# Correlation convolution, multi-head self-attention and feed-forward stages over a batch of images

A Trainium2 kernel in raw Bass, and a series of changes to it. Each change is traced through the code, then its result is given.

The kernel runs three stages over a batch of images, each with one instruction stream per engine and semaphores as the only ordering between engines. In `attention_stage` each image has 24 units, eight for each of three groups of four heads. In a unit the Tensor engine issues eight score matmuls into the `st` banks, ScalarE turns them into exponentials in `ex`, and GpSimd adds the two halves of each `ex` tile into `pair`. One unit later `weigh` accumulates the weighted values into `pv`, and two units later `sum_up` accumulates the softmax denominators into `sm`. Every four units form a group: ScalarE moves `pv` out to `pvs`, the Vector engine inverts `sm` into `inv` with `invert_sum`, and `attended` multiplies the two.

## The inputs

The reference program's inputs, by name, type and shape:

~~~text
x: float32 [8, 384, 32, 32]
L0_conv_conv_w: float32 [384, 412]
L0_conv_conv_b: float32 [384]
L1_attn_Wq: float32 [384, 384]
L1_attn_Wk: float32 [384, 384]
L1_attn_Wv: float32 [384, 384]
L1_attn_Wo: float32 [384, 384]
L1_attn_bo: float32 [384]
L1_ffn_in_weight: float32 [1536, 384]
L1_ffn_in_bias: float32 [1536]
L1_ffn_out_weight: float32 [1536, 384]
~~~

## The kernel

This version passes the check below. Parts that the changes do not touch are left out, as marked.

~~~python
from contextlib import ExitStack
import concourse.bass as bass
from concourse import mybir
F32 = mybir.dt.float32
F16 = mybir.dt.float16
ALU = mybir.AluOpType
ACT = mybir.ActivationFunctionType
AX_X = mybir.AxisListType.X
C = 384
NPIX = 1024
P = 128
KC = C // P
ROW = 32
BANK = 512
HALVES = NPIX // BANK
WSCALE = 256.0
PARTS = [(0, 0), (0, 1), (1, 0)]
def wait(eng, sem, value):
    if isinstance(value, int) and value <= 0:
        return
    eng.wait_ge(sem, value)
def wait_both(eng, first, second):
    ready = [(s, v if isinstance(v, int) else eng.to_reg(v)) for s, v in (first, second)]
    for s, v in ready:
        wait(eng, s, v)
class Names:
    def __init__(self, nc, ctx, prefix):
        self.nc, self.ctx, self.prefix = nc, ctx, prefix
    def sb(self, name, shape, dt=F32):
        return self.ctx.enter_context(self.nc.sbuf_tensor(f"{self.prefix}_{name}", shape, dt))
    def ps(self, name, shape, dt=F32):
        return self.ctx.enter_context(self.nc.psum_tensor(f"{self.prefix}_{name}", shape, dt))
    def sem(self, name):
        return self.ctx.enter_context(self.nc.semaphore(f"{self.prefix}_{name}"))
def image_tile(dram, image, lo=0, n=NPIX):
    return dram[bass.ds(image, 1), :, lo:lo + n].rearrange("a (k p) n -> p (a k) n", p=P)
K7 = 7
PAD = K7 // 2
REFERENCE_SHIFTS = ([(i - PAD, i - PAD) for i in range(K7)] + [(i - PAD, 0) for i in range(K7)]
                    + [(i - PAD, PAD - i) for i in range(K7)] + [(0, i - PAD) for i in range(K7)])
KINDS = 3
def forward_column(kind, dr):
    return kind + 1 if dr == 0 else (kind - 1) * dr
FORWARD = [(dr, forward_column(kind, dr)) for dr in range(PAD + 1) for kind in range(KINDS)]
NF = len(FORWARD)
SELF = REFERENCE_SHIFTS.count((0, 0))
CORR_ROWS = FORWARD + [(0, 0)] * SELF + [(-r, -c) for r, c in FORWARD]
NC = len(CORR_ROWS)
BACK = NF + SELF
CB = 32
def conv_stage(nc, x_in, w_main, w_corr, group_mean, masks, selectors, corr_start, out, n_images):
    EPS = 1e-5
    NORM_EPS = 1e-12
    WINDOW = (PAD + 1) * ROW
    PADDED = NPIX + PAD * ROW
    EV = KC * HALVES
    SETUP = 9
    CONSTANTS = 16 * 5
    ctx = ExitStack()
    with ctx:
        N = Names(nc, ctx, "a")
        stage_w = N.sb("stage_w", [P, KC * C])
        stage_c = N.sb("stage_c", [NC + 1, C])
        wm = [N.sb(f"wm{s}", [P, KC, C], F16) for s in range(2)]
        wc = N.sb("wc", [3 * CB, C], F16)
        gmean = N.sb("gmean", [P, KC * KC, P])
        mask = N.sb("mask", [P, KINDS + 1, ROW])
        sel = N.sb("sel", [P, KINDS + 1, BACK])
        ones = N.sb("ones", [P, P])
# ... lines 70 to 73 left out
        gm = N.sb("gm", [P, KC])
        dm = N.sb("dm", [P, KC])
        ev = N.sb("ev", [P, KC])
        rs = N.sb("rs", [P, KC])
        f = [N.sb(f"f{p}", [P, KC, NPIX]) for p in range(2)]
        sq = N.sb("sq", [P, KC, NPIX])
        sqs = N.sb("sqs", [P, NPIX])
        fs = [[N.sb(f"fs{p}{s}", [P, KC, NPIX], F16) for s in range(2)] for p in range(2)]
        nrm = N.sb("nrm", [P, NPIX])
        fn = [N.sb(f"fn{s}", [P, KC, PADDED], F16) for s in range(2)]
        picked = N.sb("picked", [P, KINDS + 1, NPIX])
        cs = [N.sb(f"cs{p}", [3 * CB, NPIX], F16) for p in range(2)]
        ob = [N.sb(f"ob{p}", [P, KC, NPIX]) for p in range(2)]
        stat = N.ps("stat", [P, NPIX])
        gram = N.ps("gram", [P, NPIX])
        corr = N.ps("corr", [P, NPIX])
        conv = [N.ps(f"conv{k}", [P, BANK]) for k in range(2)]
        w_loaded = N.sem("w_loaded")
        c_loaded = N.sem("c_loaded")
# ... lines 93 to 122 left out
        def real(i):
            return not isinstance(i, int) or 0 <= i < n_images
        def half(h):
            return slice(h * BANK, (h + 1) * BANK)
        def steps(eng, step):
# ... lines 128 to 134 left out
        def dmas(i, p, n=1):
            return 16 * n * ((i - p) // 2 + 1) if isinstance(i, int) else 8 * n * (i - p + 2)
        @block.sync
        def _(sp):
            def load(i, p):
                sp.dma_start(x[p][:, :, :], image_tile(x_in, i)).then_inc(x_loaded[p], 16)
# ... lines 141 to 174 left out
        def _(pe):
            def average(dst, column, source, done):
                for j in range(KC):
                    near = [k for k in range(KC) if abs(j - k) <= 1]
# ... lines 179 to 253 left out
        def _(dve):
# ... lines 255 to 260 left out
            def weights():
                dve.wait_ge(w_loaded, 32)
                dve.wait_ge(set_up, 4)
                h, l = (v[:, :, :].rearrange("p k n -> p (k n)") for v in wm)
                nc.vector.tensor_scalar(h, stage_w[:, :], WSCALE, None, ALU.mult).then_inc(set_up, 1)
                nc.vector.tensor_scalar(wc[0:NC + 1, :], stage_c[:, :], WSCALE, None, ALU.mult
                                        ).then_inc(set_up, 1)
# ... lines 268 to 274 left out
            def keep_shifts(i, h):
                dve.wait_ge(gram_ready, 2 * i + 1 + h)
                for kind in range(KINDS + 1):
                    last = nc.vector.tensor_tensor(
                        picked[:, kind, half(h)].rearrange("p (r c) -> p r c", c=ROW),
                        gram[:, half(h)].rearrange("p (r c) -> p r c", c=ROW),
                        mask[:, kind, None, :].broadcast_to([P, BANK // ROW, ROW]), ALU.mult)
                last.then_inc(masked, 1)
            def invert_norms(i, h):
                dve.wait_ge(norm_ready, 2 * i + 1 + h)
                nc.vector.tensor_scalar(nrm[:, half(h)], nrm[:, half(h)], NORM_EPS, None, ALU.max
                                        ).then_inc(clamped, 1)
                dve.wait_ge(clamped, 4 * i + 2 * h + 1)
                nc.vector.reciprocal(nrm[:, half(h)], nrm[:, half(h)]).then_inc(clamped, 1)
            def unit_features(i, p, n):
                if n < KC:
                    dve.wait_ge(clamped, 4 * i + 4)
                    nc.vector.tensor_tensor(sq[:, n, :], f[p][:, n, :], nrm[:, :], ALU.mult
                                            ).then_inc(fn_ready, 1)
                else:
                    k = n - KC
                    dve.wait_ge(fn_ready, KC * i + k + 1)
                    dve.wait_ge(fnhi_ready, KC * i + k + 1)
                    nc.vector.tensor_tensor(fn[1][:, k, 0:NPIX], sq[:, k, :], fn[0][:, k, 0:NPIX],
                                            ALU.subtract).then_inc(fnlo_ready, 1)
            def evict(i, p, n):
# ... lines 301 to 303 left out
                dve.wait_ge(conv_ready, EV * i + n + 1)
                nc.vector.scalar_tensor_tensor(ob[p][:, j, half(h)], conv[n % 2][:, :], 1.0 / WSCALE,
                                               ob[p][:, j, half(h)], ALU.mult, ALU.add
                                               ).then_inc(evicted, 1)
# ... lines 308 to 316 left out
            def within_groups(i):
# ... lines 318 to 324 left out
                dve.wait_ge(spread, 3 * i + 2)
                nc.vector.tensor_tensor(ev[:, :], ev[:, :], mv[:, :, 1], ALU.add).then_inc(spread, 1)
            def features(i, p):
                dve.wait_ge(gstd_ready, i + 1)
                nc.vector.reciprocal(rs[:, :], rs[:, :]).then_inc(ginv_ready, 1)
                dve.wait_ge(ginv_ready, i + 1)
                wait(dve, flo_ready, KC * (i - 1))
# ... lines 332 to 406 left out
        @block.gpsimd
        def _(pool):
            def step(s, p):
                q = 1 - p
                if real(s + 2):
                    pool.wait_ge(squared, KC * (s + 2) + 2)
                    wait(pool, ssq_ready, 2 * (s + 2))
                    nc.gpsimd.tensor_tensor(sqs[:, :], sq[:, 0, :], sq[:, 1, :], ALU.add
                                            ).then_inc(folded, 1)
                    pool.wait_ge(folded, 2 * (s + 2) + 1)
                    pool.wait_ge(squared, KC * (s + 3))
                    nc.gpsimd.tensor_tensor(sqs[:, :], sqs[:, :], sq[:, 2, :], ALU.add
                                            ).then_inc(folded, 1)
                if real(s + 1):
                    for k in range(KC):
                        pool.wait_ge(fhi_ready, KC * (s + 1) + k + 1)
                        nc.gpsimd.tensor_tensor(fs[q][1][:, k, :], f[q][:, k, :], fs[q][0][:, k, :],
                                                ALU.subtract).then_inc(flo_ready, 1)
# ... lines 425 to 454 left out
def attention_stage(nc, x_in, w_q, w_k, w_v, w_o, b_o, identity, out, n_images):
    HEAD = 32
    HG = P // HEAD
    GROUPS = KC
    STEPS = HG
    SCORES = 2 * STEPS
    NST = 3
    UNITS = 8
    IU = UNITS * GROUPS
    TILES = NPIX // P
    ITEMS = HG * TILES * HALVES
    MAXROW = 3 * HEAD
    SCALE = HEAD ** -0.5
    EPS = 1e-5
    QUARTER = BANK // 4
    NQKV = 6 * GROUPS
    FIRST = 6
    STACKED = 16 * (6 * HG + 1)
    ctx = ExitStack()
    with ctx:
        N = Names(nc, ctx, "b")
        ws = [[N.sb(f"w{n}{s}", [P, KC, C], F16) for s in range(2)] for n in "qkvo"]
        bo = N.sb("bo", [P, KC])
        ident = N.sb("ident", [P, P])
# ... lines 479 to 489 left out
        vstaged = N.sb("vstaged", [P, TILES, P])
        qst = [N.sb(f"qst{g}", [P, HG, NPIX], F16) for g in range(GROUPS)]
        kst = [N.sb(f"kst{g}", [P, HG, NPIX], F16) for g in range(GROUPS)]
        v = [N.sb(f"v{g}", [P, TILES, P]) for g in range(GROUPS)]
        mxp = [N.sb(f"mxp{e}", [P, TILES, HALVES]) for e in range(2)]
        nm = [N.sb(f"nm{e}", [P, TILES]) for e in range(2)]
        mr = [N.sb(f"mr{e}", [TILES, P], F16) for e in range(2)]
        ex = [N.sb(f"ex{k}", [P, NPIX]) for k in range(2 * HG)]
        pair = [N.sb(f"pair{k}", [P, BANK]) for k in range(2 * HG)]
        pvs = N.sb("pvs", [P, BANK])
        inv = N.sb("inv", [P, BANK])
        ao = [N.sb(f"ao{s}", [P, KC, NPIX], F16) for s in range(2)]
        ot = N.sb("ot", [P, BANK])
        xr = N.sb("xr", [P, KC, NPIX])
        room = [t[:, :, :].rearrange("p k n -> p (k n)") for t in (xr, ao[0], ao[1])]
        room = [room[0]] + [t.bitcast(F32) for t in room[1:]]
        stage_w = [room[0][:, 0:KC * C], room[0][:, KC * C:2 * KC * C], room[1][:, 0:KC * C],
                   room[2][:, 0:KC * C]]
        st = [N.ps(f"st{e}", [P, BANK]) for e in range(NST)]
        mx = [N.ps(f"mx{e}", [P, BANK]) for e in range(2)]
        pj = N.ps("pj", [P, BANK])
        pv = N.ps("pv", [P, BANK])
        sm = N.ps("sm", [P, BANK])
        w_loaded = [N.sem(f"w_loaded{n}") for n in "qkvo"]
        w_high = N.sem("w_high")
# ... lines 515 to 535 left out
        mx_ready = N.sem("mx_ready")
        mx_taken = N.sem("mx_taken")
        combined = N.sem("combined")
        turned = N.sem("turned")
        row_ready = N.sem("row_ready")
        row_loaded = [N.sem(f"row_loaded{h}") for h in range(HG)]
        st_ready = N.sem("st_ready")
        exp_ready = N.sem("exp_ready")
        pair_ready = N.sem("pair_ready")
        pv_ready = N.sem("pv_ready")
        sum_ready = N.sem("sum_ready")
        pv_moved = N.sem("pv_moved")
        sum_inverted = N.sem("sum_inverted")
        att_ready = N.sem("att_ready")
        ahi_ready = N.sem("ahi_ready")
        alo_ready = N.sem("alo_ready")
        o_ready = N.sem("o_ready")
        o_moved = N.sem("o_moved")
        o_added = N.sem("o_added")
# ... lines 555 to 574 left out
        def in_prologue(m):
            return isinstance(m, int) and m == 0
        def bank_of(m, i):
            return sm if in_prologue(m) and i % 2 else pj
        def prologue_items(i):
            first, each = 14, 6
            if i < first:
                return range(0)
            return range((i - first) * each, (i - first + 1) * each if i < NQKV - 1 else ITEMS)
        def turn_of(b, u):
            return HG * (GROUPS * b + u // UNITS + 1) + (u % UNITS) // 2 - 1
        @block.sync
        def _(sp):
            def load_x(m):
                wait(sp, zlo_ready, 2 * m)
                sp.dma_start(xl[:, :, :], image_tile(x_in, m)).then_inc(x_loaded, 16)
            def load_r(b):
                wait(sp, stored, 16 * b)
                sp.dma_start(xr[:, :, :], image_tile(x_in, b)).then_inc(r_loaded, 16)
            def stack(m, g):
# ... lines 595 to 597 left out
                else:
                    wait_both(sp, (lo_staged, 12 * m + 4 * g + 4), (v_staged, 6 * m + 2 * g + 2))
                wait(sp, pv_ready, 2 * (IU * (m - 1) + UNITS * (g + 1)))
                for dst, part, (a, b, c) in ((qst, 0, (0, 1, 0)), (kst, 1, (0, 0, 1))):
                    for r, s in enumerate((a, b, c)):
# ... lines 603 to 609 left out
            def load_row(turn, g, h):
                sp.wait_ge(row_ready, turn + 1)
                sp.dma_start(qst[g][MAXROW:MAXROW + 1, h, :], mr[h % 2][:, :]).then_inc(row_loaded[h], 16)
            def prologue():
                load_x(0)
                for n, w in enumerate((w_q, w_k, w_v, w_o)):
                    sp.dma_start(stage_w[n].rearrange("p (k n) -> p k n", k=KC),
                                 w.rearrange("(k p) n -> p k n", p=P)).then_inc(w_loaded[n], 16)
                sp.dma_start(ident[:, :], identity).then_inc(c_loaded, 16)
                sp.dma_start(bo[:, :], b_o).then_inc(c_loaded, 16)
                stack(0, 0)
                stack(0, 1)
                sp.wait_ge(w_low, 4)
                load_r(0)
                load_x(1)
                stack(0, 2)
                for h in range(HG - 1):
                    load_row(h, 0, h)
            def unit(b, u, qkv=True, maxima=True):
                g, w = u // UNITS, u % UNITS
                if w == 0:
# ... lines 631 to 639 left out
            def epilogue(b):
                sp.wait_ge(o_added, 6 * (b + 1))
                sp.dma_start(image_tile(out, b), xr[:, :, :]).then_inc(stored, 16)
                sp.wait_ge(stored, 16 * (b + 1))
# ... lines 644 to 668 left out
        def _(pe):
            free = {id(pj): None, id(sm): None}
            def take(bank, done, count):
                if free[id(bank)]:
                    wait(pe, *free[id(bank)])
                free[id(bank)] = (done, count)
            def mean(m, h):
                take(bank_of(m, h), centred, KC * (2 * m + h + 1))
                pe.wait_ge(x_folded, 4 * m + 2 * h + 2)
                nc.tensor.matmul(bank_of(m, h)[:, :], mean_w[:, :], xs[h][:, :], start=True, stop=True
                                 ).then_inc(mean_ready, 1)
            def var(m, h):
                take(bank_of(m, h), std_ready, 2 * m + h + 1)
                pe.wait_ge(sq_folded, 4 * m + 2 * h + 2)
                nc.tensor.matmul(bank_of(m, h)[:, :], mean_w[:, :], xs[h][:, :], start=True, stop=True
                                 ).then_inc(var_ready, 1)
# ... lines 685 to 717 left out
            def out_project(b, i):
                h, j = i // KC, i % KC
                take(pj, o_moved, 6 * b + i + 1)
                pe.wait_ge(ahi_ready, 6 * b + 4 + h + 1)
                pe.wait_ge(alo_ready, 6 * b + 4 + h + 1)
                for n in range(9):
                    (a, c), k = PARTS[n // KC], n % KC
                    last = nc.tensor.matmul(pj[:, :], ws[3][a][:, k, j * P:(j + 1) * P],
                                            ao[c][:, k, h * BANK:(h + 1) * BANK],
                                            start=n == 0, stop=n == 8)
                last.then_inc(o_ready, 1)
            def scores(b, u, s):
                g, w = u // UNITS, u % UNITS
                half, kp = w // 4, w % 4
                if w == 0:
                    pe.wait_ge(row_loaded[s], 16 * (GROUPS * b + g + 1))
                for e in range(2):
                    kt = 2 * kp + e
                    n = 2 * s + e
                    wait(pe, exp_ready, SCORES * (IU * b + u) + n + 1 - NST)
                    nc.tensor.matmul(st[(SCORES * u + n) % NST][:, :],
                                     kst[g][0:MAXROW + 1, s, kt * P:(kt + 1) * P],
                                     qst[g][0:MAXROW + 1, s, half * BANK:(half + 1) * BANK],
                                     start=True, stop=True).then_inc(st_ready, 1)
            def max_scores(group, m, g, item):
                h, t, half = item // (2 * TILES), item // 2 % TILES, item % 2
                wait(pe, mx_taken, ITEMS * group + item - 1)
                if item % (2 * TILES) == 1:
                    wait(pe, row_ready, HG * group + h)
                if item == 0:
                    pe.wait_ge(stacked[g], STACKED * (m + 1))
# ... lines 749 to 751 left out
            def turn(number, parity):
                pe.wait_ge(combined, number + 1)
                nc.tensor.transpose(mx[1][0:TILES, 0:P], nm[parity][:, :], ident[:, :]).then_inc(turned, 1)
            def weigh(b, u, e):
                g, w = u // UNITS, u % UNITS
                unit_no = IU * b + u
                kt = 2 * (w % 4) + e
                if e == 0:
                    pe.wait_ge(exp_ready, SCORES * (unit_no + 1))
                    if w % 4 == 0:
                        wait(pe, pv_moved, 6 * b + u // 4)
                        if w == 0:
                            pe.wait_ge(stacked[g], STACKED * (b + 1))
                for h in range(HG):
                    last = nc.tensor.matmul(pv[h * HEAD:(h + 1) * HEAD, :],
                                            v[g][:, kt, h * HEAD:(h + 1) * HEAD],
                                            ex[u % 2 * HG + h][:, e * BANK:(e + 1) * BANK],
                                            start=kt == 0, stop=kt == TILES - 1,
                                            tile_position=(0, h * HEAD))
                last.then_inc(pv_ready, 1)
            def sum_up(b, u):
                w = u % UNITS
                pe.wait_ge(pair_ready, STEPS * (IU * b + u + 1))
                if w % 4 == 0:
                    wait(pe, sum_inverted, 4 * (6 * b + u // 4))
                for h in range(HG):
                    last = nc.tensor.matmul(sm[h * HEAD:(h + 1) * HEAD, :], ones[:, :],
                                            pair[u % 2 * HG + h][:, :], start=w % 4 == 0,
                                            stop=w % 4 == 3, tile_position=(0, h * HEAD))
                last.then_inc(sum_ready, 1)
            def prologue():
                pe.wait_ge(const_set, 1)
                for h in range(HALVES):
                    mean(0, h)
                for h in range(HALVES):
                    var(0, h)
                for i in range(NQKV):
                    project(0, i)
                    project_part(0, i, 0, 9)
                    for item in prologue_items(i):
                        if item == 0:
                            pe.wait_ge(c_loaded, 32)
                        max_scores(0, 0, 0, item)
                        h = item // (2 * TILES)
                        if item % (2 * TILES) == 2 * TILES - 1 and h < HG - 1:
                            turn(h, h % 2)
                for h in range(HALVES):
                    mean(1, h)
                pe.wait_ge(row_of_ones, 3)
            def unit(b, u, out_proj=True, norm=True, qkv=True, maxima=True, load=False):
                g, w = u // UNITS, u % UNITS
                group = GROUPS * b + g + 1
                image = b + 1 if g == GROUPS - 1 else b
                lag = (b, u - 1) if u else (b - 1, IU - 1)
                before = (b, u - 2) if u > 1 else (b - 1, IU + u - 2)
                lagging = not (isinstance(b, int) and b == 0 and u == 0)
                summing = not (isinstance(b, int) and b == 0 and u < 2)
                if u == FIRST and qkv:
                    free[id(pj)] = (std_ready, 2 * b + 4)
                def maximum(s, e):
                    if maxima:
                        max_scores(group, image, (g + 1) % GROUPS, 8 * w + 2 * s + e)
                scores(b, u, 0)
                if u >= FIRST and qkv:
                    project(b + 1, u - FIRST)
                    project_part(b + 1, u - FIRST, 0, 5)
                if u < FIRST and out_proj:
                    out_project(b - 1, u)
                maximum(0, 0)
                if u >= FIRST and qkv:
                    project_part(b + 1, u - FIRST, 5, 9)
                if w == 0 or w % 2 == 0 and maxima:
                    turn(turn_of(b, u), turn_of(0, u) % 2)
                scores(b, u, 1)
                maximum(0, 1)
                maximum(1, 0)
                if summing:
                    sum_up(*before)
                if lagging:
                    weigh(*lag, 0)
                    weigh(*lag, 1)
                scores(b, u, 2)
                maximum(1, 1)
                maximum(2, 0)
                if norm and u in (1, 2):
                    var(b + 1, u - 1)
                if load and u in (21, 23):
                    mean(b + 2, u // 2 - 10)
                scores(b, u, 3)
                maximum(2, 1)
                maximum(3, 0)
                maximum(3, 1)
            def epilogue(b):
                weigh(b, IU - 1, 0)
                weigh(b, IU - 1, 1)
                sum_up(b, IU - 2)
                sum_up(b, IU - 1)
                for i in range(6):
                    out_project(b, i)
            schedule(nc.tensor, prologue, unit, epilogue)
        @block.vector
        def _(dve):
            def centre(m, h, k):
                at = slice(h * BANK, (h + 1) * BANK)
                dve.wait_ge(mean_ready, 2 * m + h + 1)
                nc.vector.tensor_tensor(xl[:, k, at], xl[:, k, at], bank_of(m, h)[:, :],
                                        ALU.subtract).then_inc(centred, 1)
            def invert_std(m, h, quarter):
                at = slice(quarter * QUARTER, (quarter + 1) * QUARTER)
                dve.wait_ge(std_ready, 2 * m + h + 1)
                nc.vector.reciprocal(std[h][:, at], std[h][:, at]).then_inc(inv_ready, 1)
            def normalise(m, h, k):
                at = slice(h * BANK, (h + 1) * BANK)
# ... lines 865 to 875 left out
            def stage_low(m, i):
                g, kind, part = i // 6, (i % 6) // 2, i % 2
                if kind == 2:
                    return
                dve.wait_ge(hi_staged, 12 * m + 4 * g + 2 * kind + part + 1)
                hi, lo = staged[g % 2][kind]
                at = slice(part * BANK, (part + 1) * BANK)
                nc.vector.scalar_tensor_tensor(lo[:, at], bank_of(m, i)[:, :], 1.0 / WSCALE, hi[:, at],
                                               ALU.mult, ALU.subtract).then_inc(lo_staged, 1)
            def take_max(group, item):
                h, t, half = item // (2 * TILES), item // 2 % TILES, item % 2
                dve.wait_ge(mx_ready, ITEMS * group + item + 1)
                nc.vector.reduce_max(mxp[h % 2][:, t, half:half + 1], mx[item % 2][:, :], AX_X
                                     ).then_inc(mx_taken, 1)
            def combine(number, parity):
                dve.wait_ge(mx_taken, 2 * TILES * (number + 1))
                wait(dve, turned, number - 1)
                nc.vector.reduce_max(nm[parity][:, :], mxp[parity][:, :, :], AX_X
                                     ).then_inc(combined, 1)
            def invert_sum(b, x, quarter):
                at = slice(quarter * QUARTER, (quarter + 1) * QUARTER)
                dve.wait_ge(sum_ready, 4 * (6 * b + x + 1))
                if quarter == 0:
                    wait(dve, att_ready, 6 * b + x)
                nc.vector.reciprocal(inv[:, at], sm[:, at]).then_inc(sum_inverted, 1)
            def attended(b, x):
                dve.wait_ge(sum_inverted, 4 * (6 * b + x + 1))
                dve.wait_ge(pv_moved, 6 * b + x + 1)
                nc.vector.tensor_tensor(pvs[:, :], pvs[:, :], inv[:, :], ALU.mult
                                        ).then_inc(att_ready, 1)
            def prologue():
                nc.vector.memset(mean_w[:, :], 1.0 / C)
                nc.vector.memset(ones[:, :], 1.0).then_inc(const_set, 1)
                nc.vector.memset(eps[:, :], EPS).then_inc(const_set, 1)
                def weight_low(n):
                    dve.wait_ge(w_high, n + 1)
                    h, l = (t[:, :, :].rearrange("p k n -> p (k n)") for t in ws[n])
                    nc.vector.scalar_tensor_tensor(l, stage_w[n], WSCALE, h, ALU.mult,
                                                   ALU.subtract).then_inc(w_low, 1)
                for h in range(HALVES):
                    for k in range(KC):
                        centre(0, h, k)
                weight_low(0)
                for quarter in range(4):
                    invert_std(0, 0, quarter)
                for k in range(KC):
                    normalise(0, 0, k)
                weight_low(1)
                for k in range(KC):
                    z_low(0, 0, k)
                for quarter in range(4):
                    invert_std(0, 1, quarter)
                for k in range(KC):
                    normalise(0, 1, k)
                weight_low(2)
                for k in range(KC):
                    z_low(0, 1, k)
                weight_low(3)
                for i in range(NQKV):
                    if not prologue_items(i):
                        stage_low(0, i)
                    for item in prologue_items(i):
                        take_max(0, item)
                        if item == prologue_items(i)[0]:
                            stage_low(0, i)
                        h = item // (2 * TILES)
                        if item % (2 * TILES) == 2 * TILES - 1 and h < HG - 1:
                            combine(h, h % 2)
                for h in range(HALVES):
                    for k in range(KC):
                        centre(1, h, k)
            def unit(b, u, out_proj=True, norm=True, qkv=True, maxima=True, load=False):
                g, w = u // UNITS, u % UNITS
                group = GROUPS * b + g + 1
                started = not (isinstance(b, int) and b == 0 and u < 4)
                def maximum(s, e):
                    if maxima:
                        take_max(group, 8 * w + 2 * s + e)
                def beside(n):
                    if started and u % 4 == 1 and n in (4, 5, 6, 7):
                        invert_sum(b, (u - 5) // 4, n - 4)
                    if started and u % 4 == 2 and n == 0:
                        attended(b, (u - 6) // 4)
                    if not maxima:
                        return
                    if n == 3 and u >= FIRST and qkv:
                        stage_low(b + 1, u - FIRST)
                    if load and u in (21, 23) and n in (5, 6):
                        for k in range(n - 5, 2 * n - 9):
                            centre(b + 2, u // 2 - 10, k)
                    if not norm:
                        return
                    if u == 2 and n in (1, 2, 4, 6):
                        invert_std(b + 1, 0, n // 2)
                    if u == 3 and n in (0, 1, 6):
                        invert_std(b + 1, 1, min(n, 2))
                    if u == 3 and n in (2, 3, 4):
                        normalise(b + 1, 0, n - 2)
                    if u == 4 and n == 0:
                        invert_std(b + 1, 1, 3)
                    if u == 4 and n in (2, 4, 6):
                        normalise(b + 1, 1, n // 2 - 1)
                    if (u, n) in ((4, 1), (5, 2), (5, 4)):
                        z_low(b + 1, 0, n // 2)
                    if u == 6 and n in (1, 3, 5):
                        z_low(b + 1, 1, n // 2)
# ... lines 982 to 986 left out
            def epilogue(b):
                for quarter in range(4):
                    invert_sum(b, 5, quarter)
                attended(b, 5)
            schedule(nc.vector, prologue, unit, epilogue)
        @block.scalar
        def _(act):
# ... lines 994 to 999 left out
            def root(m, h):
                act.wait_ge(var_ready, 2 * m + h + 1)
                nc.scalar.activation(std[h][:, :], bank_of(m, h)[:, :], ACT.Sqrt, bias=eps[:, 0:1]
                                     ).then_inc(std_ready, 1)
            def z_high(m, h):
                act.wait_ge(z_ready, 6 * m + 3 * h + 3)
                wait(act, proj_ready, NQKV * m)
                at = slice(h * BANK, (h + 1) * BANK)
                nc.scalar.activation(z[0][:, :, at], xl[:, :, at], ACT.Copy).then_inc(zhi_ready, 1)
            def stage_high(m, i):
                g, kind, part = i // 6, (i % 6) // 2, i % 2
                act.wait_ge(proj_ready, NQKV * m + i + 1)
                if i % 6 == 0:
                    if g == 2:
                        act.wait_ge(stacked[0], STACKED * (m + 1))
                    else:
                        wait(act, stacked[2 if g == 0 else 1], STACKED * m)
                if i % 6 == 4:
                    if g == 0:
# ... lines 1019 to 1037 left out
            def exponentials(b, u, s):
                unit_no = IU * b + u
                if not (isinstance(b, int) and b == 0 and u < 2):
                    act.wait_ge(pv_ready, 2 * unit_no - 2)
                    act.wait_ge(pair_ready, STEPS * unit_no + s - 2 * STEPS + 1)
                for e in range(2):
                    n = 2 * s + e
                    act.wait_ge(st_ready, SCORES * unit_no + n + 1)
                    nc.scalar.activation(ex[u % 2 * HG + s][:, e * BANK:(e + 1) * BANK],
                                         st[(SCORES * u + n) % NST][:, :], ACT.Exp,
# ... lines 1048 to 1064 left out
            def prologue():
                act.wait_ge(const_set, 2)
                act.wait_ge(c_loaded, 32)
                def weight_high(n):
                    act.wait_ge(w_loaded[n], 16)
                    nc.scalar.activation(ws[n][0][:, :, :].rearrange("p k n -> p (k n)"), stage_w[n],
                                         ACT.Copy, scale=WSCALE).then_inc(w_high, 1)
                square(0, 0)
                weight_high(0)
                root(0, 0)
                square(0, 1)
                weight_high(1)
                root(0, 1)
                z_high(0, 0)
                weight_high(2)
                z_high(0, 1)
                weight_high(3)
                for i in range(NQKV):
                    stage_high(0, i)
                    for item in prologue_items(i):
                        h = item // (2 * TILES)
                        if item % (2 * TILES) == 2 * TILES - 1 and h < HG - 1:
                            row(h, h)
            def unit(b, u, out_proj=True, norm=True, qkv=True, maxima=True, load=False):
                w = u % UNITS
                started = not (isinstance(b, int) and b == 0 and u < 4)
# ... lines 1091 to 1114 left out
            def epilogue(b):
                move_pv(b, 5)
                attended_high(b, 5)
                for i in range(6):
                    move_out(b, i)
            schedule(nc.scalar, prologue, unit, epilogue)
        @block.gpsimd
        def _(pool):
            def attended_low(b, x):
                g, h = x // 2 % GROUPS, x % 2
                at = slice(h * BANK, (h + 1) * BANK)
                pool.wait_ge(att_ready, 6 * b + x + 1)
                pool.wait_ge(ahi_ready, 6 * b + x + 1)
                nc.gpsimd.tensor_tensor(ao[1][:, g, at], pvs[:, :], ao[0][:, g, at], ALU.subtract
                                        ).then_inc(alo_ready, 1)
            def add(b, i):
                h, j = i // KC, i % KC
                at = slice(h * BANK, (h + 1) * BANK)
                pool.wait_ge(o_moved, 6 * b + i + 1)
                if i == 0:
                    pool.wait_ge(r_loaded, 16 * (b + 1))
                nc.gpsimd.tensor_tensor(xr[:, j, at], xr[:, j, at], ot[:, :], ALU.add
                                        ).then_inc(o_added, 1)
            def fold(source, h, done, count):
                nc.gpsimd.tensor_tensor(xs[h][:, :], source[:, 0, :], source[:, 1, :], ALU.add
                                        ).then_inc(done, 1)
                pool.wait_ge(done, count + 1)
                nc.gpsimd.tensor_tensor(xs[h][:, :], xs[h][:, :], source[:, 2, :], ALU.add
                                        ).then_inc(done, 1)
            def fold_x(m, h):
                if h == 0:
                    pool.wait_ge(x_loaded, 16 * (m + 1))
                wait(pool, z_ready, 6 * (m - 1) + 3 * h + 3)
                fold(xl[:, :, h * BANK:(h + 1) * BANK], h, x_folded, 4 * m + 2 * h)
            def fold_squares(m, h):
                pool.wait_ge(squared, 2 * m + h + 1)
                pool.wait_ge(mean_ready, 2 * m + h + 1)
                fold(sq, h, sq_folded, 4 * m + 2 * h)
            def prologue():
                for h in range(HALVES):
                    fold_x(0, h)
                for h in range(HALVES):
                    fold_squares(0, h)
                pool.wait_ge(sq_folded, 4)
                for g in range(GROUPS):
                    nc.gpsimd.memset(kst[g][MAXROW:MAXROW + 1, :, :], 1.0).then_inc(row_of_ones, 1)
                    pool.wait_ge(row_of_ones, g + 1)
                for h in range(HALVES):
                    fold_x(1, h)
            def unit(b, u, out_proj=True, norm=True, maxima=True, load=False, **_flags):
                unit_no = IU * b + u
                started = not (isinstance(b, int) and b == 0 and u < 4)
                for s in range(STEPS):
                    if load and u in (18, 20) and s == 1:
                        fold_x(b + 2, u // 2 - 9)
                    if norm and u in (0, 1) and s == 3:
                        fold_squares(b + 1, u)
                    if started and u % 4 == 2 and s == 1:
                        attended_low(b, (u - 6) // 4)
                    if u < FIRST and out_proj and s == 2:
                        add(b - 1, u)
                    pool.wait_ge(exp_ready, SCORES * unit_no + 2 * s + 2)
                    if s == 0 and not (isinstance(b, int) and b == 0 and u < 2):
                        pool.wait_ge(sum_ready, unit_no - 1)
                    e, both = ex[u % 2 * HG + s], pair[u % 2 * HG + s]
                    nc.gpsimd.tensor_tensor(both[:, :], e[:, 0:BANK], e[:, BANK:NPIX], ALU.add
                                            ).then_inc(pair_ready, 1)
            def epilogue(b):
                attended_low(b, 5)
                for i in range(6):
                    add(b, i)
            schedule(nc.gpsimd, prologue, unit, epilogue)
def ffn_stage(nc, x_in, w_in, b_in, w_out, out, n_images):
    HID = w_in.shape[1]
    MC = HID // P
    LAG = 2
    NH, NG, NS = 3, 3, 4
    EPS = 1e-5
    ctx = ExitStack()
    with ctx:
        N = Names(nc, ctx, "c")
# ... lines 1196 to 1241 left out
        T = 2 * n_images
# ... lines 1243 to 1259 left out
            def turn(image, p, load):
                sp.wait_ge(evicted, KC * (2 * image + p + 1))
                if load:
                    sp.dma_start(x[p][:, :, :], image_tile(x_in, image + 1, BANK * p, BANK)
                                 ).then_inc(x_loaded[p], 16)
                sp.dma_start(image_tile(out, image, BANK * p, BANK), ob[p][:, :, :]
                             ).then_inc(stored[p], 16)
# ... lines 1267 to 1275 left out
            def mean(t):
                pe.wait_ge(folded, 4 * t + 2)
                wait(pe, centred, t)
                nc.tensor.matmul(stat[0][:, :], mean_w[:, :], xs[:, :], start=True, stop=True
                                 ).then_inc(mean_ready, 1)
            def var(t):
                pe.wait_ge(folded, 4 * t + 4)
                wait(pe, std_ready, t)
                nc.tensor.matmul(stat[1][:, :], mean_w[:, :], xs[:, :], start=True, stop=True
                                 ).then_inc(var_ready, 1)
# ... lines 1286 to 1332 left out
        def _(dve):
# ... lines 1334 to 1342 left out
            def invert(t):
                dve.wait_ge(std_ready, t + 1)
                nc.vector.reciprocal(std[:, :], std[:, :]).then_inc(inv_ready, 1)
            def normalise(t):
                dve.wait_ge(inv_ready, t + 1)
# ... lines 1348 to 1403 left out
            def square(t):
                act.wait_ge(centred, t + 1)
                wait(act, folded, 4 * t)
                nc.scalar.activation(sq[:, :, :], d[:, :, :], ACT.Square).then_inc(squared, 1)
# ... lines 1408 to 1451 left out
        @block.gpsimd
        def _(pool):
            def fold(t, source, n):
                nc.gpsimd.tensor_tensor(xs[:, :], source[:, 0, :], source[:, 1, :], ALU.add
                                        ).then_inc(folded, 1)
                pool.wait_ge(folded, 4 * t + n + 1)
                nc.gpsimd.tensor_tensor(xs[:, :], xs[:, :], source[:, 2, :], ALU.add
                                        ).then_inc(folded, 1)
            def body(t, p, first, last):
                if last:
                    return
                t, p = t + 1, 1 - p
                pool.wait_ge(x_loaded[p], 16 * ((t - p) // 2 + 1) if isinstance(t, int)
                             else 8 * (t - p) + 16)
                wait(pool, var_ready, t)
                fold(t, x[p], 0)
                pool.wait_ge(squared, t + 1)
                pool.wait_ge(mean_ready, t + 1)
                fold(t, sq, 2)
            body(-1, 1, False, False)
            tiles(nc.gpsimd, body)
def program(nc, x, conv_main, conv_corr, group_mean, masks, selectors, corr_start,
            w_q, w_k, w_v, w_o, b_o, identity, w_in, b_in, w_out, out):
    n_images = x.shape[0]
    after_conv = nc.dram_tensor("after_conv", [n_images, C, NPIX], F32, kind="Internal").ap()
    after_attention = nc.dram_tensor("after_attention", [n_images, C, NPIX], F32,
# ... lines 1478 to 1482 left out
def kernel(x, L0_conv_conv_w, L0_conv_conv_b, L1_attn_Wq, L1_attn_Wk, L1_attn_Wv, L1_attn_Wo,
# ... lines 1484 to 1487 left out
    def per_partition(bias):
        return np.asarray(bias).reshape(-1, P).T
# ... lines 1490 to 1510 left out
    args = [nc.dram_tensor(name, a.shape, mybir.dt.from_np(a.dtype), kind="ExternalInput").ap()
            for name, a in arrays.items()]
    out = nc.dram_tensor("out", [x.shape[0], C, NPIX], F32, kind="ExternalOutput").ap()
# ... lines 1514 to 1517 left out
~~~

## The check

Each version is built for the chip and then run in the instruction-level simulator with its race detector on. The run must end, and the outputs must be finite and agree with the reference within bounds. A version can fail by a data race (a PSUM bank conflict among them), a semaphore race, a deadlock, NaN or inf, wrong values, a read of memory that it has not written, or a refusal by the build. The simulator fills memory that was never written with NaN and refuses most reads of bytes that still belong to an earlier tile.

## Change 1, to the kernel above

~~~diff
--- before.py
+++ after.py
@@ -803,9 +803,7 @@
                 group = GROUPS * b + g + 1
                 image = b + 1 if g == GROUPS - 1 else b
                 lag = (b, u - 1) if u else (b - 1, IU - 1)
-                before = (b, u - 2) if u > 1 else (b - 1, IU + u - 2)
                 lagging = not (isinstance(b, int) and b == 0 and u == 0)
-                summing = not (isinstance(b, int) and b == 0 and u < 2)
                 if u == FIRST and qkv:
                     free[id(pj)] = (std_ready, 2 * b + 4)
                 def maximum(s, e):
@@ -825,11 +823,10 @@
                 scores(b, u, 1)
                 maximum(0, 1)
                 maximum(1, 0)
-                if summing:
-                    sum_up(*before)
                 if lagging:
                     weigh(*lag, 0)
                     weigh(*lag, 1)
+                    sum_up(*lag)
                 scores(b, u, 2)
                 maximum(1, 1)
                 maximum(2, 0)
@@ -844,7 +841,6 @@
             def epilogue(b):
                 weigh(b, IU - 1, 0)
                 weigh(b, IU - 1, 1)
-                sum_up(b, IU - 2)
                 sum_up(b, IU - 1)
                 for i in range(6):
                     out_project(b, i)
@@ -952,10 +948,10 @@
                     if maxima:
                         take_max(group, 8 * w + 2 * s + e)
                 def beside(n):
-                    if started and u % 4 == 1 and n in (4, 5, 6, 7):
-                        invert_sum(b, (u - 5) // 4, n - 4)
-                    if started and u % 4 == 2 and n == 0:
-                        attended(b, (u - 6) // 4)
+                    if started and u % 4 == 0 and n in (4, 5, 6, 7):
+                        invert_sum(b, (u - 4) // 4, n - 4)
+                    if started and u % 4 == 1 and n == 0:
+                        attended(b, (u - 5) // 4)
                     if not maxima:
                         return
                     if n == 3 and u >= FIRST and qkv:
~~~

The change issues `sum_up` for the unit one behind, right after its `weigh`, instead of two behind, drops one epilogue call, and moves `invert_sum` and `attended` one unit earlier. Two things are to be checked: whether `pv_moved` can reach the count `attended` awaits without progress the Vector engine itself holds back, and whether `sum_up` and `invert_sum` keep `sum_ready` and `sum_inverted` in step over `sm`.

`sum_up(0, 3)` now follows `weigh(*lag, 1)` in Tensor unit 4. In Vector unit 4 `invert_sum` waits for `sum_ready` of 4, posted behind group 0's last write to `pv`; the Trainium skill's page "TensorE: Matmul & The Clock Gate" states that matmuls complete in program order. So `pv` is complete before `attended`, in Vector unit 5, waits for `pv_moved` of 1. ScalarE's supply for unit 5 is not held either: score steps 0 and 1 wait on `exp_ready`, and the maxima among them, items 40 and 41, need items up to 39, taken in Vector unit 4.

Each unit is summed once, as `lag` of the next unit or in the epilogue, so `sum_ready` is 24b + u + 1 after unit u. `invert_sum` waits for 24b + 4x + 4, the count of unit 4x + 3. Unit 4x + 4, summed in Tensor unit 4x + 5, waits for `sum_inverted` of 4(6b + x + 1), the four quarters of Vector unit 4x + 4. Their threshold is posted in Tensor unit 4x + 4 by a `sum_up` with no inversion wait, so the two counts alternate over `sm`.

Verdict: it passes the check.

Result: the version passed the check.

## Change 2, to the kernel above

~~~diff
--- before.py
+++ after.py
@@ -542,6 +542,7 @@
         st_ready = N.sem("st_ready")
         exp_ready = N.sem("exp_ready")
         pair_ready = N.sem("pair_ready")
+        pair_added = N.sem("pair_added")
         pv_ready = N.sem("pv_ready")
         sum_ready = N.sem("sum_ready")
         pv_moved = N.sem("pv_moved")
@@ -771,12 +772,12 @@
                 last.then_inc(pv_ready, 1)
             def sum_up(b, u):
                 w = u % UNITS
-                pe.wait_ge(pair_ready, STEPS * (IU * b + u + 1))
-                if w % 4 == 0:
+                pe.wait_ge(pair_added, STEPS // 2 * (IU * b + u + 1))
+                if w % 4 == 1:
                     wait(pe, sum_inverted, 4 * (6 * b + u // 4))
                 for h in range(HG):
                     last = nc.tensor.matmul(sm[h * HEAD:(h + 1) * HEAD, :], ones[:, :],
-                                            pair[u % 2 * HG + h][:, :], start=w % 4 == 0,
+                                            pair[HG + h][:, :], start=w % 4 == 1,
                                             stop=w % 4 == 3, tile_position=(0, h * HEAD))
                 last.then_inc(sum_ready, 1)
             def prologue():
@@ -824,14 +825,13 @@
                     turn(turn_of(b, u), turn_of(0, u) % 2)
                 scores(b, u, 1)
                 maximum(0, 1)
-                maximum(1, 0)
-                if summing:
-                    sum_up(*before)
                 if lagging:
                     weigh(*lag, 0)
+                maximum(1, 0)
+                maximum(1, 1)
+                scores(b, u, 2)
+                if lagging:
                     weigh(*lag, 1)
-                scores(b, u, 2)
-                maximum(1, 1)
                 maximum(2, 0)
                 if norm and u in (1, 2):
                     var(b + 1, u - 1)
@@ -839,12 +839,13 @@
                     mean(b + 2, u // 2 - 10)
                 scores(b, u, 3)
                 maximum(2, 1)
+                if lagging and u % 2 == 0:
+                    sum_up(*lag)
                 maximum(3, 0)
                 maximum(3, 1)
             def epilogue(b):
                 weigh(b, IU - 1, 0)
                 weigh(b, IU - 1, 1)
-                sum_up(b, IU - 2)
                 sum_up(b, IU - 1)
                 for i in range(6):
                     out_project(b, i)
@@ -894,7 +895,7 @@
                                      ).then_inc(combined, 1)
             def invert_sum(b, x, quarter):
                 at = slice(quarter * QUARTER, (quarter + 1) * QUARTER)
-                dve.wait_ge(sum_ready, 4 * (6 * b + x + 1))
+                dve.wait_ge(sum_ready, 2 * (6 * b + x + 1))
                 if quarter == 0:
                     wait(dve, att_ready, 6 * b + x)
                 nc.vector.reciprocal(inv[:, at], sm[:, at]).then_inc(sum_inverted, 1)
@@ -951,13 +952,23 @@
                 def maximum(s, e):
                     if maxima:
                         take_max(group, 8 * w + 2 * s + e)
+                    elif u % 2 and e == 1:
+                        dve.wait_ge(pair_ready, STEPS * (IU * b + u) + s + 1)
+                        both = pair[HG + s]
+                        nc.vector.tensor_tensor(both[:, :], both[:, :], pair[s][:, :], ALU.add
+                                                ).then_inc(pair_added, 1)
                 def beside(n):
-                    if started and u % 4 == 1 and n in (4, 5, 6, 7):
-                        invert_sum(b, (u - 5) // 4, n - 4)
+                    if not maxima:
+                        if u % 4 == 1 and n == 0:
+                            for quarter in range(4):
+                                invert_sum(b, (u - 5) // 4, quarter)
+                            attended(b, (u - 5) // 4)
+                        return
+                    if started and u % 4 == 1 and n in (0, 1, 7):
+                        invert_sum(b, (u - 5) // 4, min(n, 2))
                     if started and u % 4 == 2 and n == 0:
+                        invert_sum(b, (u - 6) // 4, 3)
                         attended(b, (u - 6) // 4)
-                    if not maxima:
-                        return
                     if n == 3 and u >= FIRST and qkv:
                         stage_low(b + 1, u - FIRST)
                     if load and u in (21, 23) and n in (5, 6):
@@ -1174,11 +1185,17 @@
                     if u < FIRST and out_proj and s == 2:
                         add(b - 1, u)
                     pool.wait_ge(exp_ready, SCORES * unit_no + 2 * s + 2)
-                    if s == 0 and not (isinstance(b, int) and b == 0 and u < 2):
-                        pool.wait_ge(sum_ready, unit_no - 1)
+                    if u % 2 and s == 0:
+                        wait(pool, sum_ready, IU // 2 * b + u // 2)
+                    if u % 2 == 0 and not (isinstance(b, int) and b == 0 and u == 0):
+                        pool.wait_ge(pair_added, STEPS // 2 * (unit_no - 2) + s + 1)
                     e, both = ex[u % 2 * HG + s], pair[u % 2 * HG + s]
                     nc.gpsimd.tensor_tensor(both[:, :], e[:, 0:BANK], e[:, BANK:NPIX], ALU.add
                                             ).then_inc(pair_ready, 1)
+                    if u % 2 and maxima:
+                        pool.wait_ge(pair_ready, STEPS * unit_no + s + 1)
+                        nc.gpsimd.tensor_tensor(both[:, :], both[:, :], pair[s][:, :], ALU.add
+                                                ).then_inc(pair_added, 1)
             def epilogue(b):
                 attended_low(b, 5)
                 for i in range(6):
~~~

The change adds each even unit's `pair` tiles into the odd unit's, on GpSimd or Vector, counts this in `pair_added`, halves the `sum_up` calls and reorders `weigh`, `scores` and the inversions. Two things are to be checked: whether each wait in the new Tensor order can be met by engines not waiting on it, and whether `pair_added` and `sum_ready` guard every read and overwrite of `pair`.

In Tensor unit 4k + 1, `weigh(*lag, 0)` waits for `pv_moved` of 6b + k. Its `pv` group ended with `weigh` in unit 4k, and the maxima ahead need only items from Vector unit 4k. In unit 4k + 2, `sum_up` of unit 4k + 1 waits for `sum_inverted` of 4(6b + k). Those quarters fall in Vector unit 4k + 1 and at n == 0 of 4k + 2, all at n == 0 of 4k + 1 without maxima. Their `sum_ready` of 2(6b + k) was posted in Tensor unit 4k. `pair_added` comes from adds in unit 4k + 1, which wait for `pair_ready`, not for this sum.

Each add waits for `pair_ready` of 4 * unit + s + 1, so both tiles are written. Four adds per odd unit bring `pair_added` to 2(24b + u + 1), exactly the wait in `sum_up`. An even unit rewrites `pair[s]` only after the preceding odd unit's add of step s; an odd unit rewrites `pair[HG + s]` only after 12b + u // 2 sums, every earlier one. Two sums per group match `2 * (6 * b + x + 1)`.

Verdict: it passes the check.

Result: the version passed the check.

## Change 3, to the kernel above

~~~diff
--- before.py
+++ after.py
@@ -776,7 +776,7 @@
                     wait(pe, sum_inverted, 4 * (6 * b + u // 4))
                 for h in range(HG):
                     last = nc.tensor.matmul(sm[h * HEAD:(h + 1) * HEAD, :], ones[:, :],
-                                            pair[u % 2 * HG + h][:, :], start=w % 4 == 0,
+                                            pair[HG + h][:, :], start=w % 4 == 1,
                                             stop=w % 4 == 3, tile_position=(0, h * HEAD))
                 last.then_inc(sum_ready, 1)
             def prologue():
~~~

The change makes `sum_up` read `pair[HG + h]` for every unit and set the start flag at `w % 4 == 1` instead of `w % 4 == 0`. Two things are to be checked: whether the tiles read in each unit hold that unit's sums and are ordered against GpSimd's writes by `pair_ready` and `sum_ready`, and whether the first matmul of each group of four into `sm` discards the earlier contents.

GpSimd still writes `pair[u % 2 * HG + s]`: unit 0 fills `pair[0]` to `pair[3]`, unit 1 fills `pair[4]` to `pair[7]`. In Tensor unit 2, `sum_up(*before)` is `sum_up(0, 0)`. It waits for `pair_ready` of `STEPS * (0 + 0 + 1)`, 4, which covers unit 0's four writes only, and then reads `pair[4]`. The write of `pair[4]` is the fifth increment. GpSimd's unit 1 waits for `exp_ready` of 10 and skips the `sum_ready` wait, because `b == 0 and u < 2`. Neither side waits for the other, so the read of `pair[4]` races with that write.

The start flag moves to `w % 4 == 1`, so unit 0's matmul has no start flag, and unit 1's matmul discards whatever `sm` still holds from the prologue together with unit 0's contribution. The earlier contents do go, at unit 1's matmul at the latest. The sums of even units in `pair[0]` to `pair[3]` are never read, so each group's denominator is wrong as well. That fault reaches `inv` only in Vector unit 5, while the race is met in Tensor unit 2.

Verdict: it fails with a data race.

Result: the version failed with a data race.

~~~text
RaceCondition: Single-core race (core 0)
READ(b_pair4) without proper synchronization with prior op WRITE(b_pair4) which is Pool instruction #67, but this READ is only synchronized with Pool instructions through #66.
Prior Instruction I-15559 :  PL TensorTensor wait:S[b_exp_ready]>=10 out=[dt.float32@b_pair4_set:[[512, 128], [1, 512]]] in=[dt.float32@b_ex4_set:[[1024, 128], [1, 512]], dt.float32@b_ex4_set+512:[[1024, 128], [1, 512]]] op=AluOpType.add  update:S[b_pair_ready]++1
Current Instruction I-4790 :  PE Matmult wait:S[b_pair_ready]>=4 out=[dt.float32@b_sm_set:[[512, 32], [1, 512]]] in=[dt.float32@b_pair4_set:[[512, 128], [1, 512]], dt.float32@b_ones_set:[[32, 128], [1, 32]]] start_tensor_calc=False stop_tensor_calc=False tile_size=(128, 32) tile_position=(0, 0) 
~~~
